# A change to a kernel

A Trainium2 kernel in raw Bass. Each change is traced through the code before it is run; then its result is given, and at the end why.

## The inputs

The reference program's inputs, by name, type and shape:

~~~text
x: float32 [64, 32, 512]
cond_128: float32 [64, 128]
fside_S_0: float32 [32]
L0_cond_W0: float32 [128, 128]
L0_cond_b0: float32 [128]
L0_cond_W1: float32 [128, 128]
L0_cond_b1: float32 [128]
L0_cond_W2: float32 [128, 8]
L0_cond_b2: float32 [8]
L0_cond_weight: float32 [8, 32, 32, 1]
L0_cond_bias_k: float32 [8, 32]
L0_ffn_W_org: float32 [512, 512]
L0_ffn_lora_down: float32 [8, 512, 64]
L0_ffn_lora_up: float32 [8, 64, 512]
L0_ffn_lora_keys: float32 [8, 128]
L0_ffn_Wq: float32 [128, 512]
L1_cond_weight: float32 [32, 8, 9]
L1_cond_c_weight: float32 [32, 128]
L1_ffn_up: float32 [16, 32, 128]
L1_ffn_down: float32 [16, 128, 32]
L1_ffn_perm: int32 [512]
~~~

## The kernel

This version passes the check below. Parts that the changes do not touch are left out, as marked.

~~~python
from contextlib import ExitStack
import numpy as np
import concourse.bass as bass
from concourse import mybir
ALU = mybir.AluOpType
ACT = mybir.ActivationFunctionType
AX = mybir.AxisListType
F32 = mybir.dt.float32
F32R = mybir.dt.float32r
I32 = mybir.dt.int32
P = 128
B, C, L = 64, 32, 512
E, R, KD = 8, 64, 128
NK = 8
H, DH, MH = 16, 32, 128
TAPS, CG = 9, 8
PH = 4
M = L // PH
BG = P // C
NG = 2
NCH = B // (BG * NG)
TN = P * NG
CB = BG * NG
BANK = 512
TPB = BANK // TN
NL = (E * R // P) // TPB
HPB = BANK // TN
NB = H // HPB
HT = H * DH // P
HPT = P // DH
GR = 8
KR = GR // HPB
SCORE_SCALE = 1.0 / (C * float(KD) ** 0.5)
assert NG == 2 and NL == 2
TAPB = 3
PACK_A = dict(condT=B, W0=P, W1=P, W2=NK, b0=1, b1=1, ident=P)
PACK_B = dict(keysT=E, cwT=C, side=C, Wq=L, W3=TAPB * P, dn=H * DH)
def offsets(pack):
    at, out = 0, {}
    for name, n in pack.items():
        out[name] = (at, at + n)
        at += n
    return out, at
def adaln_ffn(nc, x, pack_a, pack_b, wK, bk, b2, Wt, down, up, upf, idx_gather, idx_scatter, out):
# ... lines 45 to 47 left out
    with ctx:
        def sb(name, shape, dt=F32):
            return ctx.enter_context(nc.sbuf_tensor(name, shape, dt))
        def sem(name):
            return ctx.enter_context(nc.semaphore(name))
        def bank(name):
            return ctx.enter_context(nc.psum_tensor(name, [P, BANK], F32))
        ps_a = [bank("ps_a0"), bank("ps_a1")]
        ps_b = [bank("ps_b0"), bank("ps_b1")]
# ... lines 57 to 61 left out
        def A(name):
            return pa[:, col_a[name][0]:col_a[name][1]]
        def Bp(name):
            return pb[:, col_b[name][0]:col_b[name][1]]
# ... lines 66 to 72 left out
        dw_h, dw_l = sb("dw_h", [P, PH, L], F32R), sb("dw_l", [P, PH, L], F32R)
# ... lines 74 to 83 left out
        ig = sb("ig", [P, H], I32)
        isc = sb("isc", [P, HT], I32)
        xs = sb("xs", [P, NG, L])
        yf = sb("yf", [P, 2, L])
        y_h, y_l = sb("y_h", [P, PH, TN], F32R), sb("y_l", [P, PH, TN], F32R)
        ysum = sb("ysum", [P, PH, CB])
        sc_st = sb("sc_st", [CB, 4])
# ... lines 91 to 96 left out
        x1 = sb("x1", [P, NG, L])
        x1p = sb("x1p", [P, CB, M + 2])
# ... lines 99 to 101 left out
        gat = sb("gat", [P, GR, TN], F32R)
        act = sb("act", [P, KR, BANK])
        oT = sb("oT", [P, 2, TN])
        ztab = nc.dram_tensor("ztab", (2 * L, TN), F32, kind="Internal").ap()
        s_pa, s_pb, s_wk, s_idx = sem("pack_a_in"), sem("pack_b_in"), sem("kernels_in"), sem("index_in")
        s_wd, s_ww, s_wu, s_wf = sem("down_in"), sem("worg_in"), sem("up_in"), sem("heads_up_in")
        s_one = sem("ones_set")
# ... lines 109 to 119 left out
        s_rp, s_rt = sem("route_product"), sem("route_set")
        s_hw, s_lw = sem("weights_high"), sem("weights_low")
        s_x = [sem(f"x_in{g}") for g in range(NG)]
        s_mix, s_yf, s_yh, s_yl, s_ys = sem("mixed"), sem("y_full"), sem("y_high"), sem("y_low"), sem("y_summed")
        s_sc, s_sm, s_se, s_sr = sem("scores"), sem("scores_max"), sem("scores_exp"), sem("scores_recip")
        s_cf, s_ct, s_cc = sem("coef_ready"), sem("coef_turned"), sem("coefT_copied")
        s_lo, s_hf, s_hh, s_hl = sem("lora_down"), sem("h_full"), sem("h_high"), sem("h_low")
        s_bu, s_x1 = sem("base_and_up"), sem("x1_ready")
        s_xp = [sem(f"x1_phases{g}") for g in range(NG)]
        s_cv, s_zf, s_zh, s_zl = sem("convolved"), sem("z_full"), sem("z_high"), sem("z_low")
# ... lines 130 to 132 left out
        s_g = [sem(f"gathered{s}") for s in range(GR)]
        s_up, s_ga, s_dn, s_oe = sem("heads_up"), sem("activated"), sem("heads_down"), sem("oT_copied")
        s_so = [sem(f"scattered{s}") for s in range(2)]
        s_ix = sem("index_stepped")
        def before(eng, s, value):
            if not isinstance(value, int) or value > 0:
                eng.wait_ge(s, value)
        block = ctx.enter_context(nc.Block())
        @block.sync
        def _(sp):
            def load_x(i, g):
                before(sp, s_x1, NG * (i - 1) + g + 1)
                sp.dma_start(xs[:, g, :], x[bass.ds((i * NG + g) * P, P), :]).then_inc(s_x[g], 16)
            def phases(i, g):
                sp.wait_ge(s_x1, NG * i + g + 1)
                before(sp, s_xt, NG * (i - 1) + g + 1)
                for b in range(BG):
                    sp.dma_start(x1p[:, BG * g + b, 1:1 + M],
                                 x1[C * b:C * b + C, g, :].rearrange("c (r m) -> c r m", r=PH)).then_inc(s_xp[g], 16)
            def store_z(j, g):
                if g == 0:
                    for s in range(GR):
                        before(sp, s_g[s], 16 * (H // GR) * j)
                cols = slice(P * g, P * g + P)
                sp.wait_ge(s_zh, NG * j + g + 1)
                sp.dma_start(ztab[0:L, cols].rearrange("(m r) t -> m r t", r=PH),
                             z_h[:, :, cols].bitcast(F32)).then_inc(s_zt[g], 16)
                sp.wait_ge(s_zl, NG * j + g + 1)
                sp.dma_start(ztab[L:2 * L, cols].rearrange("(m r) t -> m r t", r=PH),
                             z_l[:, :, cols].bitcast(F32)).then_inc(s_zt[g], 16)
                sp.wait_ge(s_xe, NG * j + g + 1)
                sp.dma_start(out[:, bass.ds(j * TN + P * g, P)].rearrange("(m r) t -> m r t", r=PH),
                             x1T[:, :, cols]).then_inc(s_xo[g], 16)
            def chunk(i, more=True):
                if not isinstance(i, int) or i > 0:
                    for g in range(NG):
                        store_z(i - 1, g)
                for g in range(NG):
                    phases(i, g)
                    if more:
                        load_x(i + 1, g)
            sp.dma_start(pa[:, :], pack_a).then_inc(s_pa, 16)
            sp.dma_start(wK_sb[:, :, :], wK).then_inc(s_wk, 16)
            for g in range(NG):
                load_x(0, g)
            sp.dma_start(stage_w[:, 0, :], down).then_inc(s_wd, 16)
            sp.dma_start(stage_w[:, 1, :], Wt).then_inc(s_ww, 16)
            sp.dma_start(pb[:, :], pack_b).then_inc(s_pb, 16)
            sp.wait_ge(s_lw, 1)
            sp.dma_start(stage_w[:, 0, :], up).then_inc(s_wu, 16)
            sp.wait_ge(s_lw, 2)
            for q in range(HPT):
                sp.dma_start(stage_w[DH * q:DH * q + DH, 1, :], upf).then_inc(s_wf, 16)
            sp.wait_ge(s_pz, 1)
            chunk(0)
            chunk(1)
            with sp.Fori(2, NCH - 1) as i:
                chunk(i)
            chunk(NCH - 1, more=False)
            for g in range(NG):
                store_z(NCH - 1, g)
            for g in range(NG):
                sp.wait_ge(s_xo[g], 16 * NCH)
            for s in range(2):
                sp.wait_ge(s_so[s], 16 * (HT // 2) * NCH)
        @block.gpsimd
        def _(pool):
            limit = pool.alloc_register("limit")
            def value(v):
                if isinstance(v, int):
                    return v
                pool.reg_mov(limit, v)
                return limit
            def gather(j, h):
                free = value(NB * j + (h - GR) // HPB + 1 if h >= GR else NB * (j - 1) + (h + H - GR) // HPB + 1)
                pool.wait_ge(s_ix, 3)
                before(pool, s_up, free)
                pool.indirect_dma_start(
                    out=gat[:, h % GR, :].bitcast(F32), out_offset=None, in_=ztab,
                    in_offset=bass.IndirectOffsetOnAxis(ap=ig[:, h:h + 1], axis=0),
                ).then_inc(s_g[h % GR], 16)
            def scatter(j, t):
                ready = value(HT * j + t + 1)
                pool.wait_ge(s_ix, 3)
                pool.wait_ge(s_oe, ready)
                pool.indirect_dma_start(
                    out=out.rearrange("l (c t) -> (l c) t", t=TN),
                    out_offset=bass.IndirectOffsetOnAxis(ap=isc[:, t:t + 1], axis=0),
                    in_=oT[:, t % 2, :], in_offset=None, compute_op=ALU.add,
                ).then_inc(s_so[t % 2], 16)
            def chunk(j):
                for g in range(NG):
                    pool.wait_ge(s_zt[g], 32 * (j + 1))
                for h in range(GR + HPT):
                    gather(j, h)
                if not isinstance(j, int) or j > 0:
                    done = value(16 * (HT // 2) * j)
                    pool.wait_ge(s_ix, 3)
                    for s in range(2):
                        pool.wait_ge(s_so[s], done)
                    pool.tensor_scalar(isc[:, :], isc[:, :], 1.0, None, ALU.add).then_inc(s_ix, 1)
                    pool.wait_ge(s_ix, j + 3)
                for g in range(NG):
                    pool.wait_ge(s_xo[g], 16 * (j + 1))
                scatter(j, 0)
                for h in range(GR + HPT, H):
                    gather(j, h)
                for t in range(1, HT):
                    scatter(j, t)
            pool.memset(mixer[:, :, :], 0.0).then_inc(s_mz, 1)
            pool.memset(x1p[:, :, :], 0.0).then_inc(s_pz, 1)
            pool.wait_ge(s_idx, 32)
            pool.wait_ge(s_mz, 1)
            pool.wait_ge(s_pz, 1)
            for n, q in enumerate((1, 3)):
                rows = slice(DH * q, DH * q + DH)
                pool.tensor_scalar(ig[rows, :], ig[rows, :], float(L), None, ALU.add).then_inc(s_ix, 1)
                pool.wait_ge(s_ix, n + 1)
            pool.tensor_scalar(isc[:, :], isc[:, :], float(NCH), None, ALU.mult).then_inc(s_ix, 1)
            pool.wait_ge(s_ix, 3)
            chunk(0)
            with pool.Fori(1, NCH) as j:
                chunk(j)
        @block.scalar
        def _(sc):
            def high(dst, src, s, value):
                sc.wait_ge(s, value)
                sc.copy(dst, src).then_inc(s_hw, 1)
            def y_high(i, g):
                before(sc, s_bu, NG * i)
                sc.wait_ge(s_yf, NG * i + g + 1)
                sc.copy(y_h[:, :, P * g:P * g + P],
                        yf[:, g, :].rearrange("p (r t) -> p r t", r=PH)).then_inc(s_yh, 1)
            def scores_exp(i):
                sc.wait_ge(s_sm, 2 * (i + 1))
                sc.activation(coef_e[:, :], ps_c[0:CB, 0:E], ACT.Exp, bias=sc_st[:, 1:2],
                              scale=SCORE_SCALE, accum_out=sc_st[:, 2:3]).then_inc(s_se, 1)
            def z_high(j, g):
                before(sc, s_zt[g], 32 * j)
                sc.wait_ge(s_zf, NG * j + g + 1)
                sc.copy(z_h[:, :, P * g:P * g + P].rearrange("p r (b o) -> p r b o", b=BG),
                        zf[:, g, :].rearrange("p (b r o) -> p r b o", b=BG, r=PH)).then_inc(s_zh, 1)
                before(sc, s_xo[g], 16 * j)
                sc.wait_ge(s_xt, NG * j + g + 1)
                sc.copy(x1T[:, :, P * g:P * g + P].rearrange("p r (b o) -> p r b o", b=BG),
                        ps_b[g][:, :].rearrange("p (b o r) -> p r b o", b=BG, r=PH)).then_inc(s_xe, 1)
            def h_high(i, n):
                before(sc, s_bu, NG * i)
                sc.wait_ge(s_hf, NL * i + n + 1)
                sc.copy(h_h[:, TPB * n:TPB * n + TPB, :], hf[:, n, :, :]).then_inc(s_hh, 1)
            def gelu(j, k):
                sc.wait_ge(s_up, NB * j + k + 1)
                if k >= KR:
                    sc.wait_ge(s_dn, HT * j + (k - KR) * HPB // HPT + 1)
                sc.activation(act[:, k % KR, :], ps_up[k % 2][:, :], ACT.Gelu).then_inc(s_ga, 1)
            def out_tile(j, t):
                sc.wait_ge(s_dn, HT * j + t + 1)
                before(sc, s_so[t % 2], 16 * ((HT // 2) * j + t // 2))
                sc.copy(oT[:, t % 2, :], ps_dn[:, 0:TN]).then_inc(s_oe, 1)
            def heads(j):
                for t in range(HT):
                    for k in range(HPT // HPB):
                        gelu(j, t * (HPT // HPB) + k)
                    if t:
                        out_tile(j, t - 1)
                out_tile(j, HT - 1)
            def chunk(i):
                for g in range(NG):
                    y_high(i, g)
                scores_exp(i)
                for g in range(NG):
                    z_high(i - 1, g)
                for n in range(NL):
                    h_high(i, n)
                heads(i - 1)
            sc.dma_start(bk_sb[:, :], bk).then_inc(s_wk, 16)
            sc.dma_start(b2_sb[:, :], b2).then_inc(s_wk, 16)
            sc.dma_start(ig[:, :], idx_gather).then_inc(s_idx, 16)
            sc.dma_start(isc[:, :], idx_scatter).then_inc(s_idx, 16)
            sc.wait_ge(s_pa, 16)
            sc.wait_ge(s_cp, 1)
# ... lines 314 to 323 left out
            last.then_inc(s_mb, 1)
            for g in range(NG):
                y_high(0, g)
            high(Wt_h[:, :, :].rearrange("p r n -> p (r n)"), stage_w[:, 1, :], s_ww, 16)
            scores_exp(0)
            high(up_h[:, :, :].rearrange("p r n -> p (r n)"), stage_w[:, 0, :], s_wu, 16)
            for n in range(NL):
                h_high(0, n)
            high(upf_s[:, :, :].rearrange("p h m -> p (h m)"), stage_w[:, 1, :], s_wf, 16 * HPT)
            chunk(1)
            with sc.Fori(2, NCH) as i:
                chunk(i)
            for g in range(NG):
                z_high(NCH - 1, g)
            heads(NCH - 1)
        @block.vector
        def _(ve):
            def low(dst, src, high_part, n):
                ve.wait_ge(s_hw, n)
                ve.tensor_tensor(dst, src, high_part.bitcast(F32), ALU.subtract).then_inc(s_lw, 1)
            def y_full(i, g):
                ve.wait_ge(s_mix, NG * i + g + 1)
                bias = mix_bias[:, bass.ds(i * TN + P * g, P)].unsqueeze(1).broadcast_to([P, PH, P])
                ve.tensor_tensor(yf[:, g, :].rearrange("p (r t) -> p r t", r=PH),
                                 ps_a[g][:, :].rearrange("p (r t) -> p r t", r=PH), bias,
                                 ALU.add).then_inc(s_yf, 1)
                ve.wait_ge(s_yf, NG * i + g + 1)
                ve.tensor_reduce(ysum[:, :, BG * g:BG * g + BG],
                                 yf[:, g, :].rearrange("p (r b o) -> p r b o", r=PH, b=BG),
                                 AX.X, ALU.add).then_inc(s_ys, 1)
            def y_low(i, g):
                ve.wait_ge(s_yh, NG * i + g + 1)
                cols = slice(P * g, P * g + P)
                ve.tensor_tensor(y_l[:, :, cols], yf[:, g, :].rearrange("p (r t) -> p r t", r=PH),
                                 y_h[:, :, cols].bitcast(F32), ALU.subtract).then_inc(s_yl, 1)
            def scores_softmax(i):
                ve.wait_ge(s_sc, i + 1)
                ve.reduce_max(sc_st[:, 0:1], ps_c[0:CB, 0:E], AX.X).then_inc(s_sm, 1)
                ve.wait_ge(s_sm, 2 * i + 1)
                ve.tensor_scalar(sc_st[:, 1:2], sc_st[:, 0:1], -SCORE_SCALE, None, ALU.mult).then_inc(s_sm, 1)
                ve.wait_ge(s_se, i + 1)
                ve.reciprocal(sc_st[:, 3:4], sc_st[:, 2:3]).then_inc(s_sr, 1)
                ve.wait_ge(s_sr, i + 1)
                ve.tensor_scalar(coef_b[:, :, :], coef_e[:, :].unsqueeze(2).broadcast_to([CB, E, R]),
                                 sc_st[:, 3:4], None, ALU.mult).then_inc(s_cf, 1)
            def coef_turned(i):
                ve.wait_ge(s_ct, i + 1)
                ve.tensor_copy(coefT[:, :, :],
                               ps_c[:, P:P + PH * CB].rearrange("p (t b) -> p t b", t=PH)).then_inc(s_cc, 1)
            def z_full(j, g):
                ve.wait_ge(s_cv, NG * j + g + 1)
                bias = conv_bias[:, bass.ds(j * TN + P * g, P)].rearrange("p (b o) -> p b o", b=BG)
                ve.tensor_tensor(zf[:, g, :].rearrange("p (b r o) -> p b r o", b=BG, r=PH),
                                 ps_a[g][:, :].rearrange("p (b r o) -> p b r o", b=BG, r=PH),
                                 bias.unsqueeze(2).broadcast_to([P, BG, PH, C]), ALU.add).then_inc(s_zf, 1)
            def z_low(j, g):
                before(ve, s_zt[g], 32 * j)
                ve.wait_ge(s_zh, NG * j + g + 1)
                ve.tensor_tensor(z_l[:, :, P * g:P * g + P].rearrange("p r (b o) -> p r b o", b=BG),
                                 zf[:, g, :].rearrange("p (b r o) -> p r b o", b=BG, r=PH),
                                 z_h[:, :, P * g:P * g + P].bitcast(F32).rearrange("p r (b o) -> p r b o", b=BG),
                                 ALU.subtract).then_inc(s_zl, 1)
            def h_full(i, n):
                ve.wait_ge(s_lo, NL * i + n + 1)
                ve.wait_ge(s_cc, i + 1)
                by = coefT[:, TPB * n:TPB * n + TPB, :].unsqueeze(3).broadcast_to([P, TPB, CB, C])
                ve.tensor_tensor(hf[:, n, :, :].rearrange("p t (b o) -> p t b o", b=CB),
                                 ps_a[n][:, :].rearrange("p (t b o) -> p t b o", t=TPB, b=CB), by,
                                 ALU.mult).then_inc(s_hf, 1)
            def h_low(i, n):
                ve.wait_ge(s_hh, NL * i + n + 1)
                ve.tensor_tensor(h_l[:, TPB * n:TPB * n + TPB, :], hf[:, n, :, :],
                                 h_h[:, TPB * n:TPB * n + TPB, :].bitcast(F32), ALU.subtract).then_inc(s_hl, 1)
            def x1_sum(i, g):
                ve.wait_ge(s_bu, NG * i + g + 1)
                before(ve, s_xp[g], 16 * BG * i)
                ve.tensor_tensor(x1[:, g, :], ps_b[g][:, :], xs[:, g, :], ALU.add).then_inc(s_x1, 1)
            def chunk(i):
                for g in range(NG):
                    y_full(i, g)
                for g in range(NG):
                    y_low(i, g)
                scores_softmax(i)
                z_full(i - 1, 0)
                z_low(i - 1, 0)
                coef_turned(i)
                z_full(i - 1, 1)
                z_low(i - 1, 1)
                for n in range(NL):
                    h_full(i, n)
                    h_low(i, n)
                for g in range(NG):
                    x1_sum(i, g)
            ve.memset(ones[:, :], 1.0).then_inc(s_one, 1)
            ve.wait_ge(s_cp, 3)
            ve.wait_ge(s_wk, 48)
            ve.tensor_tensor(lg[:, :], ps_c[0:B, P:P + NK], b2_sb[:, :], ALU.add).then_inc(s_dv, 1)
            ve.wait_ge(s_dv, 1)
            ve.reduce_max(stat[:, 2:3], lg[:, :], AX.X).then_inc(s_dv, 1)
            ve.wait_ge(s_dv, 2)
            ve.tensor_scalar(stat[:, 0:1], stat[:, 2:3], -1.0, None, ALU.mult).then_inc(s_dv, 1)
            ve.wait_ge(s_ce, 1)
            ve.reciprocal(stat[:, 3:4], stat[:, 1:2]).then_inc(s_dv, 1)
# ... lines 427 to 461 left out
            ve.tensor_tensor(stage_o[:, :].rearrange("p (b o) -> p b o", b=B),
                             A("condT").unsqueeze(2).broadcast_to([P, B, C]),
                             Bp("cwT").unsqueeze(1).broadcast_to([P, B, C]), ALU.mult).then_inc(s_dv, 1)
            for g in range(NG):
                x1_sum(0, g)
            ve.wait_ge(s_bp, 2)
            for n, b in enumerate((*ps_up, ps_dn, ps_c)):
                last = ve.tensor_tensor(
# ... lines 470 to 474 left out
                upf_s[2 * DH:P, :, :].rearrange("p h m -> p (h m)"), 4)
            ve.wait_ge(s_cb, 1)
            chunk(1)
            with ve.Fori(2, NCH) as i:
                chunk(i)
            for g in range(NG):
                z_full(NCH - 1, g)
                z_low(NCH - 1, g)
        @block.tensor
        def _(pe):
            mm = pe.matmul
            def mix(i, g):
                pe.wait_ge(s_x[g], 16 * (i + 1))
                before(pe, s_hf, NL * (i - 1) + g + 1)
                for r in range(PH):
                    last = mm(ps_a[g][:, P * r:P * r + P], xs[:, g, P * r:P * r + P],
                              mixer[:, i * NG + g, :], start=True, stop=True)
                last.then_inc(s_mix, 1)
            def scores(i):
                pe.wait_ge(s_ys, NG * (i + 1))
                before(pe, s_cc, i)
                for r in range(PH):
                    last = mm(ps_c[0:CB, 0:E], ysum[:, r, :], route[:, r, :], start=r == 0, stop=r == PH - 1)
                last.then_inc(s_sc, 1)
            def turn_coef(i):
                pe.wait_ge(s_cf, i + 1)
                for t in range(PH):
                    last = mm(ps_c[:, P + CB * t:P + CB * t + CB], coef_b[:, 2 * t:2 * t + 2, :],
                              A("ident")[0:CB, 0:CB], start=True, stop=True)
                last.then_inc(s_ct, 1)
            def conv(j, g, last_chunk=False):
                pe.wait_ge(s_xp[g], 16 * BG * (j + 1))
                if last_chunk:
                    pe.wait_ge(s_hf, NL * j + g + 1)
                else:
                    pe.wait_ge(s_yf, NG * (j + 1) + g + 1)
                for b in range(BG):
                    for k in range(TAPB):
                        last = mm(ps_a[g][:, P * b:P * b + P], x1p[:, BG * g + b, k:k + M],
                                  Bp("W3")[:, P * k:P * k + P], start=k == 0, stop=k == TAPB - 1)
                last.then_inc(s_cv, 1)
                pe.wait_ge(s_x1, NG * j + g + 1)
                for b in range(BG):
                    last = pe.transpose(ps_b[g][:, P * b:P * b + P], x1p[:, BG * g + b, 1:1 + M], A("ident"))
                last.then_inc(s_xt, 1)
            def split_product(dst, lh, ll, rh, rl, start, stop):
                mm(dst, lh, rh, start=start, stop=False)
                mm(dst, lh, rl, start=False, stop=False)
                return mm(dst, ll, rh, start=False, stop=stop)
            def lora_down(i, n):
                if n == 0:
                    pe.wait_ge(s_yh, NG * (i + 1))
                    pe.wait_ge(s_yl, NG * (i + 1))
                if isinstance(i, int) and i == 0:
                    pe.wait_ge(s_yf, n + 1)
                else:
                    pe.wait_ge(s_zf, NG * (i - 1) + n + 1)
                for t in range(TPB):
                    w = slice(P * (TPB * n + t), P * (TPB * n + t) + P)
                    for r in range(PH):
                        last = split_product(ps_a[n][:, TN * t:TN * t + TN], dw_h[:, r, w], dw_l[:, r, w],
                                             y_h[:, r, :], y_l[:, r, :], r == 0, r == PH - 1)
                last.then_inc(s_lo, 1)
            def up_head(j, h):
                k = h // HPB
                pe.wait_ge(s_g[h % GR], 16 * ((H // GR) * j + h // GR + 1))
                if h % HPB == 0 and k >= 2:
                    pe.wait_ge(s_ga, NB * j + k - 1)
                at = TN * (h % HPB)
                last = mm(ps_up[k % 2][:, at:at + TN], upf_s[:, h, :], gat[:, h % GR, :], start=True, stop=True)
                if h % HPB == HPB - 1:
                    last.then_inc(s_up, 1)
            def down_heads(j, t):
                pe.wait_ge(s_ga, NB * j + (t + 1) * HPT // HPB)
                before(pe, s_oe, HT * j + t)
                for q in range(HPT):
                    h = HPT * t + q
                    at = TN * (h % HPB)
                    last = mm(ps_dn[DH * q:DH * q + DH, 0:TN], Bp("dn")[:, DH * h:DH * h + DH],
                              act[:, (h // HPB) % KR, at:at + TN], start=True, stop=True)
                last.then_inc(s_dn, 1)
            def base_up(i, g, j=None):
                if isinstance(i, int) and i == 0:
                    if g == 0:
                        pe.wait_ge(s_lw, 2)
                else:
                    pe.wait_ge(s_xe, NG * (i - 1) + g + 1)
                cols = slice(P * g, P * g + P)
                heads = iter(range(g * H // NG, (g + 1) * H // NG))
                for s in range(2 * PH):
                    r = s % PH
                    if s == PH and g == 0:
                        pe.wait_ge(s_hh, NL * (i + 1))
                        pe.wait_ge(s_hl, NL * (i + 1))
                        if isinstance(i, int) and i == 0:
                            pe.wait_ge(s_lw, 3)
                    src = (y_h, y_l, Wt_h, Wt_l) if s < PH else (h_h, h_l, up_h, up_l)
                    last = split_product(ps_b[g][:, :], src[0][:, r, cols], src[1][:, r, cols],
                                         src[2][:, r, :], src[3][:, r, :], s == 0, s == 2 * PH - 1)
                    if s == 2 * PH - 1:
                        last.then_inc(s_bu, 1)
                    if j is not None:
                        h = next(heads)
                        up_head(j, h)
                        if h % HPT == 1 and h // HPT > g * HT // NG:
                            down_heads(j, h // HPT - 1)
                if j is not None:
                    down_heads(j, (g + 1) * HT // NG - 1)
            def chunk(i):
                for g in range(NG):
                    mix(i, g)
                scores(i)
                conv(i - 1, 0)
                turn_coef(i)
                conv(i - 1, 1)
                for n in range(NL):
                    lora_down(i, n)
                for g in range(NG):
                    base_up(i, g, i - 1)
            pe.wait_ge(s_pa, 16)
            mm(ps_c[:, 0:B], A("W0"), A("condT"), start=True, stop=True).then_inc(s_cp, 1)
            pe.wait_ge(s_cg, 1)
            mm(ps_dn[:, 0:B], A("W1"), h1[:, :], start=True, stop=True).then_inc(s_cp, 1)
            pe.wait_ge(s_cg, 2)
            mm(ps_c[0:B, P:P + NK], h2[:, :], A("W2"), start=True, stop=True).then_inc(s_cp, 1)
            pe.wait_ge(s_dv, 5)
            pe.transpose(ps_dn[0:NK, P:P + B], lg[:, :], A("ident")[0:B, 0:B]).then_inc(s_cp, 1)
# ... lines 602 to 621 left out
            scores(0)
            pe.wait_ge(s_lw, 1)
            lora_down(0, 0)
            turn_coef(0)
            lora_down(0, 1)
            for g in range(NG):
                base_up(0, g)
            pe.wait_ge(s_dv, 8)
            pe.wait_ge(s_cc, 1)
            for n, b in enumerate((*ps_up, ps_dn, ps_c)):
                last = mm(b[:, :], ones[:, :], stage_o[:, BANK * n:BANK * n + BANK], start=True, stop=True)
            last.then_inc(s_bp, 1)
            pe.wait_ge(s_cb, 1)
            pe.wait_ge(s_lw, 4)
            chunk(1)
            with pe.Fori(2, NCH) as i:
                chunk(i)
            for g in range(NG):
                conv(NCH - 1, g, last_chunk=True)
            for h in range(H):
                up_head(NCH - 1, h)
                if h % HPT == 1 and h > HPT:
                    down_heads(NCH - 1, h // HPT - 1)
            down_heads(NCH - 1, HT - 1)
def phased(a, axis):
    a = np.moveaxis(a, axis, -1)
    a = a.reshape(*a.shape[:-1], M, PH).swapaxes(-1, -2).reshape(*a.shape[:-1], L)
    return np.moveaxis(a, -1, axis)
def conv_blocks(w):
    out = np.zeros((C, PH, TAPB, PH, C), w.dtype)
    for o in range(C):
        rows = slice(o // CG * CG, o // CG * CG + CG)
        for rp in range(PH):
            for k in range(TAPB):
                for r in range(PH):
                    tap = PH * k + rp - r
                    if 0 <= tap < TAPS:
                        out[rows, rp, k, r, o] = w[o, :, tap]
    return out.reshape(P, TAPB * P)
def by_partition(a):
    return a.reshape(-1, P, a.shape[1]).swapaxes(0, 1).reshape(P, -1)
def kernel(**inputs):
# ... lines 664 to 670 left out
    pack_b = [a["L0_ffn_lora_keys"].T, a["L1_cond_c_weight"].T, np.tile(a["fside_S_0"], (P, 1)),
              phased(a["L0_ffn_Wq"], 1), conv_blocks(a["L1_cond_weight"]),
              a["L1_ffn_down"].transpose(1, 0, 2).reshape(MH, H * DH)]
    arrays = {
# ... lines 675 to 677 left out
        "wK": np.tile(wk, (1, 1, BG, 1)).reshape(NK, C, P),
        "bk": a["L0_cond_bias_k"],
        "b2": np.tile(a["L0_cond_b2"], (B, 1)),
# ... lines 681 to 684 left out
        "idx_gather": np.tile(perm.reshape(H, DH).T, (HPT, 1)),
# ... lines 686 to 689 left out
    for name, v in arrays.items():
        v = feed[f"in_{name}"] = np.ascontiguousarray(v)
        args.append(nc.dram_tensor(f"in_{name}", v.shape, mybir.dt.from_np(v.dtype), kind="ExternalInput").ap())
    args.append(nc.dram_tensor("out_t", (L, B * C), F32, kind="ExternalOutput").ap())
# ... lines 694 to 697 left out
~~~

## The check

Each version is built for the chip and then run in the instruction-level simulator with its race detector on. The run must end, and the outputs must be finite and agree with the reference within bounds. A version can fail by a data race, a semaphore race, a deadlock, NaN or inf, wrong values, a read of memory that it has not written, or a refusal by the build. The simulator fills memory that was never written with NaN and refuses most reads of bytes that still belong to an earlier tile.

## Change 1, to the kernel above

~~~diff
--- before.py
+++ after.py
@@ -30,6 +30,7 @@
 HPT = P // DH
 GR = 8
 KR = GR // HPB
+EARLY = 3
 SCORE_SCALE = 1.0 / (C * float(KD) ** 0.5)
 assert NG == 2 and NL == 2
 TAPB = 3
@@ -84,6 +85,7 @@
         ig = sb("ig", [P, H], I32)
         isc = sb("isc", [P, HT], I32)
         xs = sb("xs", [P, NG, L])
+        xr = sb("xr", [P, NG, L])
         yf = sb("yf", [P, 2, L])
         y_h, y_l = sb("y_h", [P, PH, TN], F32R), sb("y_l", [P, PH, TN], F32R)
         ysum = sb("ysum", [P, PH, CB])
@@ -102,7 +104,7 @@
         gat = sb("gat", [P, GR, TN], F32R)
         act = sb("act", [P, KR, BANK])
         oT = sb("oT", [P, 2, TN])
-        ztab = nc.dram_tensor("ztab", (2 * L, TN), F32, kind="Internal").ap()
+        ztab = nc.dram_tensor("ztab", (NCH * 2 * L, TN), F32, kind="Internal").ap()
         s_pa, s_pb, s_wk, s_idx = sem("pack_a_in"), sem("pack_b_in"), sem("kernels_in"), sem("index_in")
         s_wd, s_ww, s_wu, s_wf = sem("down_in"), sem("worg_in"), sem("up_in"), sem("heads_up_in")
         s_one = sem("ones_set")
@@ -120,6 +122,7 @@
         s_rp, s_rt = sem("route_product"), sem("route_set")
         s_hw, s_lw = sem("weights_high"), sem("weights_low")
         s_x = [sem(f"x_in{g}") for g in range(NG)]
+        s_xc = sem("x_kept")
         s_mix, s_yf, s_yh, s_yl, s_ys = sem("mixed"), sem("y_full"), sem("y_high"), sem("y_low"), sem("y_summed")
         s_sc, s_sm, s_se, s_sr = sem("scores"), sem("scores_max"), sem("scores_exp"), sem("scores_recip")
         s_cf, s_ct, s_cc = sem("coef_ready"), sem("coef_turned"), sem("coefT_copied")
@@ -137,11 +140,14 @@
         def before(eng, s, value):
             if not isinstance(value, int) or value > 0:
                 eng.wait_ge(s, value)
+        def there(j):
+            return not isinstance(j, int) or 0 <= j < NCH
         block = ctx.enter_context(nc.Block())
         @block.sync
         def _(sp):
             def load_x(i, g):
-                before(sp, s_x1, NG * (i - 1) + g + 1)
+                before(sp, s_mix, NG * (i - 1) + g + 1)
+                before(sp, s_xc, NG * (i - 1) + g + 1)
                 sp.dma_start(xs[:, g, :], x[bass.ds((i * NG + g) * P, P), :]).then_inc(s_x[g], 16)
             def phases(i, g):
                 sp.wait_ge(s_x1, NG * i + g + 1)
@@ -150,27 +156,24 @@
                     sp.dma_start(x1p[:, BG * g + b, 1:1 + M],
                                  x1[C * b:C * b + C, g, :].rearrange("c (r m) -> c r m", r=PH)).then_inc(s_xp[g], 16)
             def store_z(j, g):
-                if g == 0:
-                    for s in range(GR):
-                        before(sp, s_g[s], 16 * (H // GR) * j)
                 cols = slice(P * g, P * g + P)
                 sp.wait_ge(s_zh, NG * j + g + 1)
-                sp.dma_start(ztab[0:L, cols].rearrange("(m r) t -> m r t", r=PH),
+                sp.dma_start(ztab[bass.ds(2 * L * j, L), cols].rearrange("(m r) t -> m r t", r=PH),
                              z_h[:, :, cols].bitcast(F32)).then_inc(s_zt[g], 16)
                 sp.wait_ge(s_zl, NG * j + g + 1)
-                sp.dma_start(ztab[L:2 * L, cols].rearrange("(m r) t -> m r t", r=PH),
+                sp.dma_start(ztab[bass.ds(2 * L * j + L, L), cols].rearrange("(m r) t -> m r t", r=PH),
                              z_l[:, :, cols].bitcast(F32)).then_inc(s_zt[g], 16)
                 sp.wait_ge(s_xe, NG * j + g + 1)
                 sp.dma_start(out[:, bass.ds(j * TN + P * g, P)].rearrange("(m r) t -> m r t", r=PH),
                              x1T[:, :, cols]).then_inc(s_xo[g], 16)
             def chunk(i, more=True):
-                if not isinstance(i, int) or i > 0:
-                    for g in range(NG):
+                for g in range(NG):
+                    if there(i - 1):
                         store_z(i - 1, g)
+                    if more:
+                        load_x(i + 1, g)
                 for g in range(NG):
                     phases(i, g)
-                    if more:
-                        load_x(i + 1, g)
             sp.dma_start(pa[:, :], pack_a).then_inc(s_pa, 16)
             sp.dma_start(wK_sb[:, :, :], wK).then_inc(s_wk, 16)
             for g in range(NG):
@@ -220,24 +223,36 @@
                     out_offset=bass.IndirectOffsetOnAxis(ap=isc[:, t:t + 1], axis=0),
                     in_=oT[:, t % 2, :], in_offset=None, compute_op=ALU.add,
                 ).then_inc(s_so[t % 2], 16)
+            def step(tile, by, value_after):
+                pool.tensor_scalar(tile, tile, float(by), None, ALU.add).then_inc(s_ix, 1)
+                pool.wait_ge(s_ix, value_after)
             def chunk(j):
+                if not isinstance(j, int) or j > 0:
+                    done = value(16 * (H // GR) * j)
+                    pool.wait_ge(s_ix, 3)
+                    for s in range(GR):
+                        pool.wait_ge(s_g[s], done)
+                    step(ig[:, :], 2 * L, 2 * j + 2)
                 for g in range(NG):
                     pool.wait_ge(s_zt[g], 32 * (j + 1))
-                for h in range(GR + HPT):
+                for h in range(GR):
+                    gather(j, h)
+                if not isinstance(j, int) or j > 0:
+                    scatter(j - 1, HT - 1)
+                for h in range(GR, GR + HPT):
                     gather(j, h)
                 if not isinstance(j, int) or j > 0:
                     done = value(16 * (HT // 2) * j)
                     pool.wait_ge(s_ix, 3)
                     for s in range(2):
                         pool.wait_ge(s_so[s], done)
-                    pool.tensor_scalar(isc[:, :], isc[:, :], 1.0, None, ALU.add).then_inc(s_ix, 1)
-                    pool.wait_ge(s_ix, j + 3)
+                    step(isc[:, :], 1, 2 * j + 3)
                 for g in range(NG):
                     pool.wait_ge(s_xo[g], 16 * (j + 1))
                 scatter(j, 0)
                 for h in range(GR + HPT, H):
                     gather(j, h)
-                for t in range(1, HT):
+                for t in range(1, HT - 1):
                     scatter(j, t)
             pool.memset(mixer[:, :, :], 0.0).then_inc(s_mz, 1)
             pool.memset(x1p[:, :, :], 0.0).then_inc(s_pz, 1)
@@ -253,6 +268,7 @@
             chunk(0)
             with pool.Fori(1, NCH) as j:
                 chunk(j)
+            scatter(NCH - 1, HT - 1)
         @block.scalar
         def _(sc):
             def high(dst, src, s, value):
@@ -289,22 +305,36 @@
                 sc.wait_ge(s_dn, HT * j + t + 1)
                 before(sc, s_so[t % 2], 16 * ((HT // 2) * j + t // 2))
                 sc.copy(oT[:, t % 2, :], ps_dn[:, 0:TN]).then_inc(s_oe, 1)
-            def heads(j):
-                for t in range(HT):
-                    for k in range(HPT // HPB):
-                        gelu(j, t * (HPT // HPB) + k)
-                    if t:
-                        out_tile(j, t - 1)
-                out_tile(j, HT - 1)
+            def keep_x(i, g):
+                sc.wait_ge(s_x[g], 16 * (i + 1))
+                before(sc, s_x1, NG * (i - 1) + g + 1)
+                sc.copy(xr[:, g, :], xs[:, g, :]).then_inc(s_xc, 1)
+            def late_heads(j, k):
+                if there(j):
+                    gelu(j, k)
+                    if k % 2 == 0:
+                        out_tile(j, k // 2 - 1)
+            def early_heads(j):
+                for k in range(EARLY):
+                    gelu(j, k)
             def chunk(i):
                 for g in range(NG):
                     y_high(i, g)
                 scores_exp(i)
+                z_high(i - 1, 0)
+                late_heads(i - 2, 3)
                 for g in range(NG):
-                    z_high(i - 1, g)
-                for n in range(NL):
-                    h_high(i, n)
-                heads(i - 1)
+                    keep_x(i, g)
+                h_high(i, 0)
+                late_heads(i - 2, 4)
+                z_high(i - 1, 1)
+                late_heads(i - 2, 5)
+                h_high(i, 1)
+                late_heads(i - 2, 6)
+                late_heads(i - 2, 7)
+                if there(i - 2):
+                    out_tile(i - 2, HT - 1)
+                early_heads(i - 1)
             sc.dma_start(bk_sb[:, :], bk).then_inc(s_wk, 16)
             sc.dma_start(b2_sb[:, :], b2).then_inc(s_wk, 16)
             sc.dma_start(ig[:, :], idx_gather).then_inc(s_idx, 16)
@@ -324,6 +354,8 @@
             last.then_inc(s_mb, 1)
             for g in range(NG):
                 y_high(0, g)
+            for g in range(NG):
+                keep_x(0, g)
             high(Wt_h[:, :, :].rearrange("p r n -> p (r n)"), stage_w[:, 1, :], s_ww, 16)
             scores_exp(0)
             high(up_h[:, :, :].rearrange("p r n -> p (r n)"), stage_w[:, 0, :], s_wu, 16)
@@ -333,9 +365,18 @@
             chunk(1)
             with sc.Fori(2, NCH) as i:
                 chunk(i)
-            for g in range(NG):
-                z_high(NCH - 1, g)
-            heads(NCH - 1)
+            z_high(NCH - 1, 0)
+            late_heads(NCH - 2, 3)
+            late_heads(NCH - 2, 4)
+            z_high(NCH - 1, 1)
+            for k in range(5, NB):
+                late_heads(NCH - 2, k)
+            out_tile(NCH - 2, HT - 1)
+            for k in range(NB):
+                gelu(NCH - 1, k)
+                if k and k % 2 == 0:
+                    out_tile(NCH - 1, k // 2 - 1)
+            out_tile(NCH - 1, HT - 1)
         @block.vector
         def _(ve):
             def low(dst, src, high_part, n):
@@ -374,7 +415,7 @@
                 ve.wait_ge(s_cv, NG * j + g + 1)
                 bias = conv_bias[:, bass.ds(j * TN + P * g, P)].rearrange("p (b o) -> p b o", b=BG)
                 ve.tensor_tensor(zf[:, g, :].rearrange("p (b r o) -> p b r o", b=BG, r=PH),
-                                 ps_a[g][:, :].rearrange("p (b r o) -> p b r o", b=BG, r=PH),
+                                 ps_a[0][:, :].rearrange("p (b r o) -> p b r o", b=BG, r=PH),
                                  bias.unsqueeze(2).broadcast_to([P, BG, PH, C]), ALU.add).then_inc(s_zf, 1)
             def z_low(j, g):
                 before(ve, s_zt[g], 32 * j)
@@ -388,7 +429,7 @@
                 ve.wait_ge(s_cc, i + 1)
                 by = coefT[:, TPB * n:TPB * n + TPB, :].unsqueeze(3).broadcast_to([P, TPB, CB, C])
                 ve.tensor_tensor(hf[:, n, :, :].rearrange("p t (b o) -> p t b o", b=CB),
-                                 ps_a[n][:, :].rearrange("p (t b o) -> p t b o", t=TPB, b=CB), by,
+                                 ps_a[1][:, :].rearrange("p (t b o) -> p t b o", t=TPB, b=CB), by,
                                  ALU.mult).then_inc(s_hf, 1)
             def h_low(i, n):
                 ve.wait_ge(s_hh, NL * i + n + 1)
@@ -397,23 +438,28 @@
             def x1_sum(i, g):
                 ve.wait_ge(s_bu, NG * i + g + 1)
                 before(ve, s_xp[g], 16 * BG * i)
-                ve.tensor_tensor(x1[:, g, :], ps_b[g][:, :], xs[:, g, :], ALU.add).then_inc(s_x1, 1)
-            def chunk(i):
-                for g in range(NG):
-                    y_full(i, g)
+                ve.wait_ge(s_xc, NG * i + g + 1)
+                ve.tensor_tensor(x1[:, g, :], ps_b[g][:, :], xr[:, g, :], ALU.add).then_inc(s_x1, 1)
+            def chunk(i, more=True):
                 for g in range(NG):
                     y_low(i, g)
                 scores_softmax(i)
                 z_full(i - 1, 0)
                 z_low(i - 1, 0)
                 coef_turned(i)
+                h_full(i, 0)
+                h_low(i, 0)
                 z_full(i - 1, 1)
                 z_low(i - 1, 1)
-                for n in range(NL):
-                    h_full(i, n)
-                    h_low(i, n)
-                for g in range(NG):
-                    x1_sum(i, g)
+                h_full(i, 1)
+                h_low(i, 1)
+                sums(i, more)
+            def sums(i, more=True):
+                x1_sum(i, 0)
+                if more:
+                    for g in range(NG):
+                        y_full(i + 1, g)
+                x1_sum(i, 1)
             ve.memset(ones[:, :], 1.0).then_inc(s_one, 1)
             ve.wait_ge(s_cp, 3)
             ve.wait_ge(s_wk, 48)
@@ -462,8 +508,7 @@
             ve.tensor_tensor(stage_o[:, :].rearrange("p (b o) -> p b o", b=B),
                              A("condT").unsqueeze(2).broadcast_to([P, B, C]),
                              Bp("cwT").unsqueeze(1).broadcast_to([P, B, C]), ALU.mult).then_inc(s_dv, 1)
-            for g in range(NG):
-                x1_sum(0, g)
+            sums(0)
             ve.wait_ge(s_bp, 2)
             for n, b in enumerate((*ps_up, ps_dn, ps_c)):
                 last = ve.tensor_tensor(
@@ -475,8 +520,9 @@
                 upf_s[2 * DH:P, :, :].rearrange("p h m -> p (h m)"), 4)
             ve.wait_ge(s_cb, 1)
             chunk(1)
-            with ve.Fori(2, NCH) as i:
+            with ve.Fori(2, NCH - 1) as i:
                 chunk(i)
+            chunk(NCH - 1, more=False)
             for g in range(NG):
                 z_full(NCH - 1, g)
                 z_low(NCH - 1, g)
@@ -485,7 +531,10 @@
             mm = pe.matmul
             def mix(i, g):
                 pe.wait_ge(s_x[g], 16 * (i + 1))
-                before(pe, s_hf, NL * (i - 1) + g + 1)
+                if g == 0:
+                    before(pe, s_zf, NG * (i - 1))
+                else:
+                    before(pe, s_hf, NL * i)
                 for r in range(PH):
                     last = mm(ps_a[g][:, P * r:P * r + P], xs[:, g, P * r:P * r + P],
                               mixer[:, i * NG + g, :], start=True, stop=True)
@@ -504,13 +553,13 @@
                 last.then_inc(s_ct, 1)
             def conv(j, g, last_chunk=False):
                 pe.wait_ge(s_xp[g], 16 * BG * (j + 1))
-                if last_chunk:
-                    pe.wait_ge(s_hf, NL * j + g + 1)
+                if g == 0 and not last_chunk:
+                    pe.wait_ge(s_yf, NG * (j + 1) + 1)
                 else:
-                    pe.wait_ge(s_yf, NG * (j + 1) + g + 1)
+                    before(pe, s_zf, NG * j + g)
                 for b in range(BG):
                     for k in range(TAPB):
-                        last = mm(ps_a[g][:, P * b:P * b + P], x1p[:, BG * g + b, k:k + M],
+                        last = mm(ps_a[0][:, P * b:P * b + P], x1p[:, BG * g + b, k:k + M],
                                   Bp("W3")[:, P * k:P * k + P], start=k == 0, stop=k == TAPB - 1)
                 last.then_inc(s_cv, 1)
                 pe.wait_ge(s_x1, NG * j + g + 1)
@@ -525,14 +574,13 @@
                 if n == 0:
                     pe.wait_ge(s_yh, NG * (i + 1))
                     pe.wait_ge(s_yl, NG * (i + 1))
-                if isinstance(i, int) and i == 0:
-                    pe.wait_ge(s_yf, n + 1)
+                    pe.wait_ge(s_yf, NG * (i + 1))
                 else:
-                    pe.wait_ge(s_zf, NG * (i - 1) + n + 1)
+                    pe.wait_ge(s_hf, NL * i + n)
                 for t in range(TPB):
                     w = slice(P * (TPB * n + t), P * (TPB * n + t) + P)
                     for r in range(PH):
-                        last = split_product(ps_a[n][:, TN * t:TN * t + TN], dw_h[:, r, w], dw_l[:, r, w],
+                        last = split_product(ps_a[1][:, TN * t:TN * t + TN], dw_h[:, r, w], dw_l[:, r, w],
                                              y_h[:, r, :], y_l[:, r, :], r == 0, r == PH - 1)
                 last.then_inc(s_lo, 1)
             def up_head(j, h):
@@ -553,14 +601,16 @@
                     last = mm(ps_dn[DH * q:DH * q + DH, 0:TN], Bp("dn")[:, DH * h:DH * h + DH],
                               act[:, (h // HPB) % KR, at:at + TN], start=True, stop=True)
                 last.then_inc(s_dn, 1)
-            def base_up(i, g, j=None):
+            def pair(j, k):
+                if there(j):
+                    for h in range(HPB * k, HPB * k + HPB):
+                        up_head(j, h)
+            def base_up(i, g, heads=()):
                 if isinstance(i, int) and i == 0:
-                    if g == 0:
-                        pe.wait_ge(s_lw, 2)
+                    pe.wait_ge(s_lw, 2)
                 else:
                     pe.wait_ge(s_xe, NG * (i - 1) + g + 1)
                 cols = slice(P * g, P * g + P)
-                heads = iter(range(g * H // NG, (g + 1) * H // NG))
                 for s in range(2 * PH):
                     r = s % PH
                     if s == PH and g == 0:
@@ -573,24 +623,30 @@
                                          src[2][:, r, :], src[3][:, r, :], s == 0, s == 2 * PH - 1)
                     if s == 2 * PH - 1:
                         last.then_inc(s_bu, 1)
-                    if j is not None:
-                        h = next(heads)
-                        up_head(j, h)
-                        if h % HPT == 1 and h // HPT > g * HT // NG:
-                            down_heads(j, h // HPT - 1)
-                if j is not None:
-                    down_heads(j, (g + 1) * HT // NG - 1)
-            def chunk(i):
-                for g in range(NG):
-                    mix(i, g)
+                    for at, work, j, n in heads:
+                        if at == s and there(j):
+                            work(j, n)
+            def down(j, t):
+                if there(j):
+                    down_heads(j, t)
+            def chunk(i, more=True):
                 scores(i)
                 conv(i - 1, 0)
+                pair(i - 2, 3)
                 turn_coef(i)
+                lora_down(i, 0)
+                down(i - 2, 1)
+                pair(i - 2, 4)
                 conv(i - 1, 1)
-                for n in range(NL):
-                    lora_down(i, n)
-                for g in range(NG):
-                    base_up(i, g, i - 1)
+                pair(i - 2, 5)
+                lora_down(i, 1)
+                down(i - 2, 2)
+                pair(i - 2, 6)
+                base_up(i, 0, [(1, pair, i - 2, 7), (4, down, i - 2, 3)])
+                if more:
+                    for g in range(NG):
+                        mix(i + 1, g)
+                base_up(i, 1, [(1, pair, i - 1, 0), (3, pair, i - 1, 1), (6, down, i - 1, 0), (7, pair, i - 1, 2)])
             pe.wait_ge(s_pa, 16)
             mm(ps_c[:, 0:B], A("W0"), A("condT"), start=True, stop=True).then_inc(s_cp, 1)
             pe.wait_ge(s_cg, 1)
@@ -624,8 +680,10 @@
             lora_down(0, 0)
             turn_coef(0)
             lora_down(0, 1)
-            for g in range(NG):
-                base_up(0, g)
+            base_up(0, 0)
+            for g in range(NG):
+                mix(1, g)
+            base_up(0, 1)
             pe.wait_ge(s_dv, 8)
             pe.wait_ge(s_cc, 1)
             for n, b in enumerate((*ps_up, ps_dn, ps_c)):
@@ -634,15 +692,24 @@
             pe.wait_ge(s_cb, 1)
             pe.wait_ge(s_lw, 4)
             chunk(1)
-            with pe.Fori(2, NCH) as i:
+            with pe.Fori(2, NCH - 1) as i:
                 chunk(i)
-            for g in range(NG):
-                conv(NCH - 1, g, last_chunk=True)
-            for h in range(H):
-                up_head(NCH - 1, h)
-                if h % HPT == 1 and h > HPT:
-                    down_heads(NCH - 1, h // HPT - 1)
-            down_heads(NCH - 1, HT - 1)
+            chunk(NCH - 1, more=False)
+            conv(NCH - 1, 0, last_chunk=True)
+            pair(NCH - 2, 3)
+            down(NCH - 2, 1)
+            pair(NCH - 2, 4)
+            conv(NCH - 1, 1, last_chunk=True)
+            pair(NCH - 2, 5)
+            down(NCH - 2, 2)
+            pair(NCH - 2, 6)
+            pair(NCH - 2, 7)
+            down(NCH - 2, 3)
+            for k in range(NB):
+                pair(NCH - 1, k)
+                if k and k % 2 == 0:
+                    down(NCH - 1, k // 2 - 1)
+            down(NCH - 1, HT - 1)
 def phased(a, axis):
     a = np.moveaxis(a, axis, -1)
     a = a.reshape(*a.shape[:-1], M, PH).swapaxes(-1, -2).reshape(*a.shape[:-1], L)
~~~

### Trace

1. The diff, in its order.
- Adds `EARLY = 3`, the SBUF tile `xr` and the semaphore `s_xc`. `ztab` grows to `NCH * 2 * L` rows. Adds `there(j)`.
- SP: `load_x` waits on `s_mix` and `s_xc` instead of `s_x1`. `store_z` loses its `s_g` waits and writes rows at `2*L*j`. `load_x` moves ahead of `phases`.
- Pool: `step` advances `ig` and `isc`. `scatter(j - 1, HT - 1)` moves into the next chunk.
- ACT: `heads` is replaced by `late_heads`, `early_heads` and `keep_x`, with a new tail.
- DVE: `z_full` reads only `ps_a[0]` and `h_full` only `ps_a[1]`. `y_full(i + 1)` moves into `sums(i)`, and `x1_sum` reads `xr`.
- PE: `mix`, `conv` and `lora_down` get new banks and waits. The heads are spread by `pair` and `down`, with a new prologue and tail.

2. Constants: TN = 256, HPB = 2, NB = 8, HT = 4, HPT = 4, KR = 4, H = 16, NCH = 8. Pair k covers heads 2k and 2k+1, and output tile t needs pairs 2t and 2t+1.

3. Bank `ps_a[0]`: can a writer overtake a reader? `conv(i-1,0)` waits `s_yf >= 2i+1`, so `y_full(i,0)` has read the bank. `conv(i-1,1)` waits `s_zf >= 2(i-1)+1`, so `z_full(i-1,0)` is done. `mix(i+1,0)` waits `s_zf >= 2i`, so `z_full(i-1,1)` is done. For `mix(1,0)` that value is 0 and no wait is issued, but `lora_down(0,0)`, earlier on PE, waits `s_yf >= 2`. The bank is covered.

4. Bank `ps_a[1]`: `lora_down(i,0)` waits `s_yf >= 2(i+1)`, which covers `y_full(i,1)`. `lora_down(i,1)` waits `s_hf >= 2i+1`. `mix(i+1,1)` waits `s_hf >= 2(i+1)`. Each follows the previous reader.

5. `xs` and `xr`: `load_x(i,g)` needs both readers of the old bytes, `mix(i-1,g)` and `keep_x(i-1,g)`, and waits for both. `keep_x(i,g)` waits `s_x1 >= 2(i-1)+g+1` before overwriting `xr`. `x1_sum` waits `s_xc >= 2i+g+1` before reading it. The first read of `xr` follows `keep_x(0,g)` in the ACT prologue. An SBUF-to-SBUF `sc.copy` is legal.

6. `yf` and `ysum` are now rewritten earlier. `y_full(i+1,g)` follows `y_low(i,g)` on DVE, which has waited for `s_yh`, and its own wait on `s_mix` names a matmul that follows `lora_down(i,0)` on PE, which waits `s_yl >= 2(i+1)`, so both readers of `yf` are past. For `ysum`, the wait on `s_mix` names a matmul that follows `scores(i)` on PE, and the Trainium skill's tensor engine page says matmuls complete in program order. No conflict here.

7. Pool counts: `s_ix` is 3 after set-up. At j=1, `step(ig)` waits 4 and `step(isc)` waits 5, which are 2j+2 and 2j+3. At j=7 they are 16 and 17. The `ig` step waits for every earlier gather through `s_g >= 32j`... with H // GR = 2, that is 16·2·j. The `isc` step waits for both scatter slots at 32j, after `scatter(j-1,3)`. The counts agree. `ztab` row blocks are disjoint per chunk, so dropping the `s_g` waits exposes no overwrite.

8. ACT heads, by hand. The old `heads(j)` issued `out_tile` for t = 0, 1, 2 and 3. Does the new split still issue all four?
- `early_heads(j)` is `for k in range(EARLY): gelu(j, k)`, so k = 0, 1, 2 and no `out_tile`.
- `late_heads(j, k)` issues `out_tile(j, k // 2 - 1)` when k is even. It is called with k = 3, 4, 5, 6, 7, so k=4 gives tile 1 and k=6 gives tile 2.
- `out_tile(i - 2, HT - 1)` gives tile 3.
Tile 0 would come from k=2, but k=2 is in `early_heads`. For j = 0 to 6 tile 0 is issued nowhere. Only the tail for j = NCH-1, which runs every k through `if k and k % 2 == 0`, issues it.

9. Is the missing tile waited for? `down_heads(j, t)` has `before(pe, s_oe, HT * j + t)`, and `s_oe` is incremented only in `out_tile`, among the printed lines. The left-out ACT lines 314 to 323 are set-up before `y_high(0, g)` and are untouched by the diff.

10. Running the first trips:
- PE `chunk(1)`: every i-2 = -1 item is skipped by `there`. `base_up(1,1)` runs pair(0,0), pair(0,1), down(0,0) and pair(0,2). down(0,0) waits `s_ga >= 2`, and its `s_oe` value is 0, so no wait is issued. After it `s_dn` is 1.
- ACT `chunk(1)` ends with gelu(0,0), (0,1) and (0,2). `s_ga` is 3 and `s_oe` is 0.
- PE at i=2: `scores(2)`, `conv(1,0)`, `pair(0,3)` (whose `s_ga >= 2` holds), `turn_coef(2)`, `lora_down(2,0)`, then `down(0,1)`. The last waits `s_ga >= 4` and `s_oe >= 1`.
- ACT at i=2: `y_high`, `scores_exp`, `z_high(1,0)`, then `late_heads(0,3)`. That does gelu(0,3), so `s_ga` is 4, and k=3 is odd, so no tile. Then `keep_x`, `h_high(2,0)` and `late_heads(0,4)`. gelu(0,4) waits `s_up >= 5`, since `NB * j + k + 1` is 5.
- `s_up` is 4 after `pair(0,3)`. The fifth increment is `pair(0,4)`, which PE issues after `down(0,1)`.

11. So PE stands at `s_oe >= 1`, and ACT stands at `s_up >= 5` with its next `out_tile` behind that wait. Each engine's stream is in order, so neither passes. Could another engine raise `s_oe`? Pool's `scatter(0,0)` only waits for it, at 1. DVE stops at `z_full(1,1)` at the latest, since `conv(1,1)` is behind PE. The cycle is closed on every schedule.

12. Is the trip reached? The `Fori(2, NCH - 1)` body on PE and the `Fori(2, NCH)` body on ACT both start with i=2, and `there` returns True for a loop value. The work ahead, such as `conv(1,0)` on `s_xp[0] >= 64`, depends on SP `phases(1,0)`. That follows `load_x(2,1)`, which needs `mix(1,1)` and `keep_x(1,1)`, both issued in earlier parts of their streams. `store_z(0,1)` needs `z_high(0,1)` from ACT `chunk(1)`. Nothing blocks earlier.

13. Could an earlier fault take precedence? `ps_up`: pair(j,0) and pair(j,1) follow down(j-1,3), which waited for all eight gelus of j-1. `act` slots 0 to 2 are rewritten by gelu(j,0..2) only after pairs that follow down(j-1,3) on PE. `ps_b[g]`: `base_up` waits `s_xe`, and the transpose waits `s_x1`. `x1p`: `phases` waits `s_xt`. No race shows before the stall. `xr` adds 4 KiB per partition; the SBUF total is partly in left-out lines, so it cannot be formed.

14. Weighing: one certain fault stands, the lost `out_tile(j, 0)`. PE and ACT should wait on each other for ever at i=2, in the first loop trip. Were the waits somehow passed, the tile count would be short as well. The forecast is a deadlock.

Verdict before the run: it deadlocks (chance of passing: 3 in 100).

### Result

The version deadlocked.

~~~text
DeadlockException: Deadlock detected!
simulate(): machine quiescent with 21 timeline(s) still parked — deadlock:
  Core 0: ACT waits for PE, PE waits for ACT.
  The program has branches, so an instruction said to be still to come may never run.
  Core 0: ACT is stuck at I-2242 (FusedRegOps, just before kernel.py:303): heads_up (Sem165) is 4 and must be >= 5. PE I-1586 (Matmult, kernel.py:592) adds 1 on each pass of its loop, and PE is stuck in that loop at I-1627; 28 more instructions would add to it.
  Core 0: PE is stuck at I-1627 (Matmult, kernel.py:601): oT_copied (Sem168) is 0 and must be >= 1. ACT I-707 (TensorCopy, kernel.py:307) would add 1, but comes 4 instructions after I-2242, where ACT is stuck; 9 more instructions would add to it.
  Core 0: PL is stuck at I-322 (RegisterMove, just before kernel.py:221): oT_copied (Sem168) is 0 and must be >= 1. ACT I-707 (TensorCopy, kernel.py:307) would add 1, but comes 4 instructions after I-2242, where ACT is stuck; 9 more instructions would add to it.
  Core 0: DVE is stuck at I-2249 (FusedRegOps, just before kernel.py:417): convolved (Sem147) is 3 and must be >= 4. PE I-1558 (Matmult, kernel.py
~~~

## Trying a fix

Steps 8 to 11 found this fault: `oT_copied` is 0 against PE's wait for 1, and `heads_up` is 4 against ACT's wait for 5. `early_heads` must supply tile 0 after `gelu(j, 2)`, before ACT reaches the wait for pair 4.

~~~diff
--- before.py
+++ after.py
@@ -318,4 +318,6 @@
                 for k in range(EARLY):
                     gelu(j, k)
+                    if k and k % 2 == 0:
+                        out_tile(j, k // 2 - 1)
             def chunk(i):
                 for g in range(NG):
~~~

`down(j, 0)` precedes `pair(j, 2)` on PE, so the new copy's `s_dn` wait can be met. Its slot wait, 32j on `s_so[0]`, ends with `scatter(j - 1, 2)`, for which `out_tile(j - 1, 2)` is already issued. `s_oe` then rises four per chunk, as `down_heads` and `scatter` expect. The loop beyond i=2 is newly exercised: indirect gathers from `ztab` now overlap stores to later row blocks, which may expose a race if the whole table is counted as read. Chance of passing: 83 in 100.

The patched version passed the check.

The run confirms the count: every `s_oe` wait is met, and the race feared over `ztab` was not reported. It was not run on a chip. The patch cures the fault and undoes no line of the change. "`early_heads` must supply tile 0 after `gelu(j, 2)`" is too strong: by the code, `down(j, 0)` needs only gelus 0 and 1, and a copy in `late_heads` at k=3 would also precede the wait for pair 4.

## Why change 1 failed

The rule comes from the code: a wait needs an increment that the engine which makes it can still reach. Before the change `heads` issued tiles 0 to 2 in its loop and tile 3 right after it, each before the `gelu` whose pair follows that tile's successor on PE. The Trainium skill's page on debugging hangs lists unsatisfiable semaphore waits as a cause, so a chip would hang too (not run).

The trace in hindsight. Steps 8 to 11 decided it, and they hold, including Pool at `scatter(0,0)` and DVE at `z_full(1,1)`.

Some details are false. Step 1 gives `mix` a new bank; it still writes `ps_a[g]`, and only its waits change. Step 6 says "both readers of `yf`"; there are three, `y_high`, `y_low` and the `tensor_reduce` into `ysum`. Step 12 says `conv(1,0)` waits "on `s_xp[0] >= 64`"; with BG = 4 and j = 1 it is 16·4·2 = 128.

The first result settles that nothing blocked before trip i=2. Step 9 leaned on the left-out ACT lines adding no `s_oe`; the printed 0 confirms it. Step 13's space sum stayed open; the build got through. The pass of the patched version bears out the counts of steps 3 to 7 and 13 for the later trips and the tail, which the failing version never reached.

To carry over. When a loop over tiles is split into early and late parts, list the tile indices that each part issues and check that their union is the old set. Then check that every wait on the per-tile semaphore still has a reachable increment.
